# A change to a kernel

A Trainium2 kernel in raw Bass. Each change is traced through the code before it is run; then its result is given, and at the end why.

## The inputs

From the reference program:

~~~python
kernel_name = 'mk_adj_resnorm_d2_adj_r2_dfec11'
_drawn_inputs = setup_inputs
def setup_inputs(seed: int=0):
    np.random.seed(seed)
    _w = jnp.asarray
    def _rec_inputs():
        import jax
        import jax.numpy as jnp
        _gk = jax.random.key(seed)
        x = -0.000929 + 1 * jax.random.normal(jax.random.fold_in(_gk, 1), (4096, 128), jnp.float32)
        _a = jax.random.bernoulli(jax.random.fold_in(_gk, 2), 0.000976562, (4096, 4096))
        _a = jnp.logical_or(_a, jnp.swapaxes(_a, -1, -2))
        _a = jnp.logical_or(_a, jnp.eye(4096, dtype=bool))
        adj = _a.astype(jnp.int32)
        return (x, adj)
    x, adj = _rec_inputs()
    def _L0_gnn_setup():
        import jax, jax.numpy as jnp
        import numpy as np
        NEG_INF = -9000000000000000.0
        ALPHA = 0.2
        key = jax.random.key(seed)
        k1, k2, k3, k4 = jax.random.split(key, 4)
        N, F_IN, H, D = (4096, 128, 4, 32)
        h = jax.random.normal(k1, (N, F_IN), dtype=jnp.float32)
        adj = jax.random.randint(k2, (N, N), 0, 2, dtype=jnp.int32)
        W = jax.random.normal(k3, (F_IN, H * D), dtype=jnp.float32) * (1.0 / np.sqrt(F_IN))
        a = jax.random.normal(k4, (1, H, 2 * D), dtype=jnp.float32)
        return {'h': h, 'adj': adj, 'W': W, 'a': a}
    _L0_gnn_all = _L0_gnn_setup()
    _L0_gnn_in = {k: v for k, v in _L0_gnn_all.items() if k in ('W', 'a')}
    del _L0_gnn_all
    def _L1_gnn_setup():
        import jax, jax.numpy as jnp
        import numpy as np
        EPS = 1e-07
        MAX_NORM = 1.0 - 0.001
        ALPHA = 0.2
        NEG_INF = -9000000000000000.0
        def _proj(x, max_norm=MAX_NORM):
            norm = jnp.clip(jnp.linalg.norm(x, axis=-1, keepdims=True), EPS)
            return jnp.where(norm > max_norm, x / norm * max_norm, x)
        def _logmap0(x):
            norm = jnp.clip(jnp.linalg.norm(x, axis=-1, keepdims=True), EPS, 1.0 - EPS)
            return jnp.arctanh(norm) * x / norm
        def _expmap0(v):
            norm = jnp.clip(jnp.linalg.norm(v, axis=-1, keepdims=True), EPS)
            return jnp.tanh(norm) * v / norm
        key = jax.random.key(seed)
        k1, k2, k3 = jax.random.split(key, 3)
        N, D = (6144, 128)
        x = jax.random.normal(k1, (N, D), dtype=jnp.float32) * 0.01
        adj = jax.random.randint(k2, (N, N), 0, 2, dtype=jnp.int32)
        a = jax.random.normal(k3, (2 * D, 1), dtype=jnp.float32) * 0.2
        a = _proj(a, 0.9)
        return {'x': x, 'adj': adj, 'a': a}
    _L1_gnn_all = _L1_gnn_setup()
    _L1_gnn_in = {k: v for k, v in _L1_gnn_all.items() if k in ('a',)}
    del _L1_gnn_all
    return {'x': x, 'adj': adj, 'L0_gnn_W': _L0_gnn_in['W'], 'L0_gnn_a': _L0_gnn_in['a'], 'L1_gnn_a': _L1_gnn_in['a']}
def setup_inputs(seed=0):
    import zlib
    import numpy as np
    out = dict(_drawn_inputs(seed))
    spreads = {}
    factors = {}
    for name, (base, spread) in spreads.items():
        noise = np.random.default_rng([zlib.crc32(name.encode()), seed]).standard_normal(out[name].shape)
        drawn = base * np.exp(spread * noise) if base else spread * noise
        out[name] = jnp.asarray(drawn.astype(out[name].dtype))
    for name, factor in factors.items():
        out[name] = (out[name] * factor).astype(out[name].dtype)
    return out
~~~

## The kernel

This version passes the check below. Parts that the changes do not touch are left out, as marked.

~~~python
import concourse.bass as bass
from concourse import mybir
from contextlib import ExitStack
F32, BF16, FP8, I32, U8, U16 = (mybir.dt.float32, mybir.dt.bfloat16, mybir.dt.float8e4, mybir.dt.int32, mybir.dt.uint8,
                                mybir.dt.uint16)
ALU = mybir.AluOpType
ACT = mybir.ActivationFunctionType
AXX = mybir.AxisListType.X
P = 128
SLOPE = 0.2
NEG_INF = 9.0e15
EPS = 1e-7
# ... lines 13 to 22 left out
class Chain:
    def __init__(self, engine, semaphore):
        self.engine, self.semaphore, self.count = engine, semaphore, 0
    def post(self, instruction):
        self.count += 1
        instruction.then_inc(self.semaphore, 1)
        return self.count
    def need(self, count):
        self.engine.wait_ge(self.semaphore, count)
    def __call__(self, instruction):
        self.need(self.post(instruction))
def newton_root(step, root, square, scratch):
# ... lines 35 to 38 left out
    step(e.tensor_tensor(root, root, scratch, ALU.add))
    step(e.tensor_scalar(root, root, 0.5, None, ALU.mult))
def over(ap, tiles, width):
    return ap.rearrange("p (t o) -> p t o", o=1).broadcast_to([P, tiles, width])
def two_layer_gat(nc, x, adj, W, a0, a1, out):
    N, F = x.shape
    H, D = a0.shape[1], a0.shape[2] // 2
# ... lines 46 to 52 left out
    CT = 8
    C = CT * P
    NC = T // CT
    JU = 4
    UH = T // JU
    U = H * UH
    NB = CT // 2
    SLOTS, ABOVE_SLOTS = 6, 2
    K0 = D + 1
    K1 = F + 1
# ... lines 63 to 76 stand in the diff
    QUARTERS = 4
# ... lines 78 to 84 stand in the diff
            return range(0)
        n, k = last - first + 1, u - first
        return range(k * Q // n, (k + 1) * Q // n)
    RT = 4
    R = RT * P
    NR = T // RT
    GT = 8
# ... lines 92 to 95 left out
    EARLY = T - CT
    score_rows = nc.dram_tensor("score_rows", (2 * H, N), F32, kind="Internal").ap()
# ... lines 98 to 100 left out
    masks_kept = nc.dram_tensor("masks_kept", (NC, P, PAIRS, C // 2), I32, kind="Internal").ap()
    ctx = ExitStack()
    with ctx:
        def sb(name, shape, dt=F32, where=ctx):
            return where.enter_context(nc.sbuf_tensor(name, shape, dt))
        def sem(name):
            return ctx.enter_context(nc.semaphore(name))
        def sems(*names):
            return [sem(n) for n in names]
        ident = sb("ident", [P, P])
        feat = sb("feat", [P, T, F])
        a1_spread = sb("a1_spread", [P, 2, F])
        scores = sb("scores", [P, T, 2 * H])
        var = sb("var", [P, T])
        dots = sb("dots", [P, 2, T])
        flag = sb("flag", [1, 1], I32)
        bank = [ctx.enter_context(nc.psum_tensor(f"bank{i}", [P, BANK], F32)) for i in range(8)]
        fast = ExitStack()
        odd = sb("odd", [P, 8], F32, fast)
        odd_row = sb("odd_row", [1, P], F32, fast)
        empties = sb("empties", [P, T], F32, fast)
        lift = sb("lift", [P, H, T], F32, fast)
        neg_d, above_d, below_d = (sb(n, [P, H, T], F32, fast) for n in ("neg_d", "above_d", "below_d"))
        stats = sb("stats", [P, CT, 6], F32, fast)
        mean_var = sb("mean_var", [P, CT, 2], F32, fast)
        inverse = sb("inverse", [P, CT], F32, fast)
        moving = sb("moving", [P, T, H, W0], BF16, fast)
        masks = sb("masks", [P, 2, T * C], FP8, fast)
        ring = sb("ring", [P, SLOTS + ABOVE_SLOTS, JU * C], FP8, fast)
        adj_tiles = sb("adj_tiles", [P, AHEAD, N], FP8, fast)
        s_rows = sb("s_rows", [P, 2, C], F32, fast)
        ident_b = sb("ident_b", [P, P], BF16, fast)
        evac = sb("evac", [P, CT, 2, K0], F32, fast)
        mixed = sb("mixed", [P, CT, K0], F32, fast)
        first_part = sb("first_part", [P, T * K0], F32, fast)
        second_part = sb("second_part", [P, T * K0], F32, fast)
        attended = first_part[:, 0:CT * F].rearrange("p (t f) -> p t f", f=F)
        work = second_part[:, 0:CT * F].rearrange("p (t f) -> p t f", f=F)
        parts0 = [part[:, :].rearrange("p (t k) -> p t k", k=K0) for part in (first_part, second_part)]
        idle = masks[:, 1, :].bitcast(F32)
        featT = idle[:, 0:N]
        values = idle[:, N:2 * N].rearrange("p (t f) -> p t f", f=F)
        spare = masks[:, 0, :].bitcast(F32)[:, 6 * C:8 * C]
        proj = spare[:, 0:F + 2 * H]
        wa = spare[:, 256:256 + 2 * F].rearrange("p (k h d) -> p k h d", k=2, h=H)
# ... lines 146 to 149 left out
        turned_scores = masks[0:T, 0, :].bitcast(F32)[:, 4 * C:5 * C].rearrange("t (k p) -> t k p", k=2 * H)
# ... lines 151 to 191 left out
        fast_close = dict(
            work=of_ring(RT, F).rearrange("p (t f) -> p t f", f=F),
            result=of_ring(2, RT, F).rearrange("p (y t f) -> p y t f", y=2, f=F),
            small=of_ring(8, RT).rearrange("p (k t) -> p k t", t=RT),
            stats=of_ring(RT, 6).rearrange("p (t k) -> p t k", k=6),
            mean_var=of_ring(RT, 2).rearrange("p (t k) -> p t k", k=2))
# ... lines 198 to 208 left out
        x_in = sems(*(f"x_in{k}" for k in range(XPARTS)))
        small_in, ident_zero, ident_ready, ones_ready, ident_b_ready = sems(
            "small_in", "ident_zero", "ident_ready", "ones_ready", "ident_b_ready")
        a_spread, dve_steps, proj_ready, weights_ready, transposed, T_copied, projected, taken = sems(
            "a_spread", "dve_steps", "proj_ready", "weights_ready", "transposed", "T_copied", "projected", "taken")
        s_spread, s_first, scores_turned, scores_copied, exp_given, scores_out, values_out = sems(
            "s_spread", "s_first", "scores_turned", "scores_copied", "exp_given", "scores_out", "values_out")
        cast_asked, cast_given, side_done, a1_taken, turned, turned_out, kept = sems(
            "cast_asked", "cast_given", "side_done", "a1_taken", "turned", "turned_out", "kept")
        quarter_in = sems("quarter_in0", "quarter_in1")
        adj_in = sems(*(f"adj_in{k}" for k in range(AHEAD)))
        s_in = sems("s_head_in0", "s_head_in1")
        s_read_act, s_read_dve = sems("s_read_act", "s_read_dve")
# ... lines 222 to 227 stand in the diff
        cast1_asked, cast1_given, moving1_ready = sems("cast1_asked", "cast1_given", "moving1_ready")
        mask_in = sems("mask_in0", "mask_in1")
        s_run_in = sems("s_run_in0", "s_run_in1")
        signs1_ready, below1_ready, group_ready, tile_ready, pair_taken, last_above = sems(
            "signs1_ready", "below1_ready", "group_ready", "tile_ready", "pair_taken", "last_above")
        check_loaded = sems(*(f"check_loaded{n}" for n in range(CB)))
        check_done, odd_ready, odd_in, flag_ready = sems("check_done", "odd_ready", "odd_in", "flag_ready")
        turn_bank = [bank[4 + i] for i in range(4)]
        class Closing:
            def __init__(self, name, work, result, small, stats, mean_var, inv_std):
                self.work, self.result, self.small, self.stats, self.mean_var = work, result, small, stats, mean_var
                self.inv_std = inv_std
                self.asked, self.given, self.ready = sems(f"{name}_asked", f"{name}_given", f"{name}_ready")
                self.stored = sems(f"{name}_stored0", f"{name}_stored1")
                self.turns, self.answers, self.stores = 0, 0, [0, 0]
            def dve(self, step, v, e, lo=0, hi=RT):
                dve, y, tiles = step.engine, e % 2, hi - lo
                raw2, raw, scratch, norm, gain, big, root = (self.small[:, k, lo:hi] for k in range(7))
                work, result = self.work[:, lo:hi, :], self.result[:, y, lo:hi, :]
                before = self.turns
                self.turns += 3
                step(dve.tensor_tensor(work, v, v, ALU.mult))
                dve.reduce_sum(raw2, work, axis=AXX).then_inc(self.asked, 1)
# ... lines 251 to 277 left out
                dve.tensor_scalar(raw2, self.mean_var[:, lo:hi, 1], LN_EPS, None, ALU.add).then_inc(self.asked, 1)
# ... lines 279 to 285 left out
            def dve_tile(self, step, v, e, t):
                dve, y = step.engine, e % 2
                raw2, raw, scratch, norm, gain, quarter, root = (self.small[:, k, t:t + 1] for k in range(7))
                work, result = self.work[:, t, :], self.result[:, y, t, :]
# ... lines 290 to 292 left out
                dve.reduce_sum(raw2, work, axis=AXX).then_inc(self.asked, 1)
# ... lines 294 to 317 left out
                dve.tensor_scalar(raw2, self.mean_var[:, t, 1:2], LN_EPS, 0.25, ALU.add, ALU.mult).then_inc(self.asked, 1)
# ... lines 319 to 352 left out
        def roots_ask(step, rows, lo, hi, asked):
            dve = step.engine
            step(dve.tensor_scalar(rows[:, 0, lo:hi], var[:, lo:hi], LN_EPS, None, ALU.add))
            dve.tensor_scalar(rows[:, 1, lo:hi], var[:, lo:hi], float(F), None, ALU.mult).then_inc(asked, 1)
        def logs_ask(step, rows, inv_std, lo, hi, asked):
# ... lines 358 to 365 left out
            dve.tensor_scalar(minus, norm, -1.0, 1.0, ALU.mult, ALU.add).then_inc(asked, 1)
# ... lines 367 to 373 left out
        def gains(step, rows, inv_std, lo, hi, d1, s1, ready):
# ... lines 375 to 384 left out
            dve.tensor_tensor(d1[:, lo:hi], dots[:, 1, lo:hi], ratio, ALU.mult)
            dve.tensor_tensor(s1[:, lo:hi], dots[:, 0, lo:hi], ratio, ALU.mult).then_inc(ready, 1)
        def hidden_sum(step, source, work, c):
            dve = step.engine
            flat = lambda ap: ap.rearrange("p t f -> p (t f)")
            mine = feat[:, c * CT:(c + 1) * CT, :]
            step(dve.scalar_tensor_tensor(out=flat(work), in0=flat(work), scalar=1.0, in1=flat(mine),
                                          op0=ALU.min, op1=ALU.add))
            return step.post(dve.scalar_tensor_tensor(out=flat(work), in0=flat(source), scalar=0.0, in1=flat(work),
                                                      op0=ALU.max, op1=ALU.add))
        def moments(step, work, stats):
            for t in range(CT):
                last = step.engine.bn_stats(stats[:, t, 0:6], work[:, t, :])
            return step.post(last)
        def centre(step, work, stats, mean_var, c):
            dve = step.engine
            for t in range(CT):
                last = dve.bn_aggr(mean_var[:, t, :], stats[:, t, 0:6])
            step(last)
            dve.tensor_copy(var[:, c * CT:(c + 1) * CT], mean_var[:, :, 1])
            return step.post(dve.tensor_tensor(feat[:, c * CT:(c + 1) * CT, :], work,
                                               mean_var[:, :, 0:1].broadcast_to([P, CT, F]), ALU.subtract))
        def dot(step, work, c, k):
            dve = step.engine
# ... lines 409 to 414 stand in the diff
                pool.dma_start(quarter[:, k % 2, :].rearrange("p (q r n) -> p q r n", r=2, n=C)[:, q, :, :],
                               adj_blocks[:, q, :, k * C:(k + 1) * C]).then_inc(quarter_in[k % 2], 16)
        def load_adj(pool, c, t):
            pool.dma_start(adj_tiles[:, t % AHEAD, :], adj_blocks[:, c * (CT // 2) + t // 2, t % 2, :])\
                .then_inc(adj_in[t % AHEAD], 16)
        def turn_quarter(pe, k):
            pe.wait_ge(quarter_in[k % 2], 16 * NB * (k // 2 + 1))
            src = quarter[:, k % 2, :].rearrange("p (t n) -> p t n", n=C).bitcast(BF16)
            for m in range(CT // 2):
                n = k * (CT // 2) + m
# ... lines 425 to 431 left out
                last.then_inc(turned, 1)
        def take_quarter(act, k, some=range(CT // 2)):
            for m in some:
                n = k * (CT // 2) + m
                act.wait_ge(turned, n + 1)
# ... lines 437 to 440 left out
        def turn_group(pe, c, q):
            t = q // QT
            if q % QT == 0:
                pe.wait_ge(adj_in[t % AHEAD], 16 * ((c - 1) * (CT // AHEAD) + t // AHEAD + 1))
            pe.wait_ge(turned_out, c * Q + (q - 3))
# ... lines 446 to 450 left out
            last.then_inc(turned, 1)
        def take_group(act, c, q):
            t, j = q // QT, (q % QT) * GQ
            act.wait_ge(turned, c * Q + (q + 1))
# ... lines 455 to 458 left out
        def weigh_values(dve, h):
            for b in range(2):
                dve.wait_ge(exp_given, b + 1)
# ... lines 462 to 466 left out
                dve.tensor_copy(parts0[b][:, :, D:K0], weight).then_inc(cast_asked, 1)
        def take_high(dve, h):
            for b in range(2):
                dve.wait_ge(cast_given, 4 * h + b + 1)
                dve.tensor_tensor(parts0[b], parts0[b], all_columns[:, :, h, b, 0, :], ALU.subtract).then_inc(cast_asked, 1)
# ... lines 472 to 491 left out
        def wait_slot(engine, c, u):
            n = c * U + u - SLOTS
            if n >= 0:
                engine.wait_ge(unit_done, n + 1)
# ... lines 496 to 499 left out
        def wait_s(engine, c, u):
            h = u // UH
            if c == 0 and h < 2:
                engine.wait_ge(s_first, 2 * (h + 1))
            else:
                engine.wait_ge(s_in[h % 2], c * 32 + 16 * (h // 2))
        def act_unit(act, c, u):
# ... lines 507 to 517 left out
            if g == UH - 1:
                act.wait_ge(signs_ready, act_count(c, u + 1))
                act.sem_inc(s_read_act, 1)
# ... lines 521 to 529 left out
        def dve_unit(dve, c, u):
# ... lines 531 to 539 left out
            if c == 0 and h == 0 and g % 2 == 0:
                dve.wait_ge(turned_out, (g // 2 + 1) * (Q // QUARTERS))
            elif c > 0 and u == 0:
                dve.wait_ge(turned_out, (c + 1) * Q)
# ... lines 544 to 547 left out
            else:
                dve.wait_ge(compared, dve_count(c, u + 1))
                dve.tensor_tensor(below, below, m, ALU.bitwise_and).then_inc(done, 1)
                if all(ON_ACT[c * U + u + 1:c * U + (h + 1) * UH]):
                    dve.sem_inc(s_read_dve, 1)
# ... lines 553 to 558 left out
        def pe_unit(pe, c, u):
# ... lines 560 to 562 left out
            pe.wait_ge(unit_ready, c * U + (u + 1))
            below = below_slot(c, u)
            for t in range(CT):
                b, at = t // 2, (t % 2) * W0
                if g == 0 and t % 2 == 0 and (c > 0 or h > 0):
                    pe.wait_ge(acc_taken, c * (H * NB) + ((h - 1) * NB + b + 1))
                for k in range(JU):
                    j = g * JU + k
                    mine = slice(t * P, (t + 1) * P)
                    of_below = j_tile(below, k)[:, mine]
                    if DIRECT[c * U + u]:
                        of_all = j_tile(masks[:, c % 2, :], j)[:, mine]
                        weighed = ((of_all, 0, PARTS * K0), (of_below, 0, W0))
                    else:
                        weighed = ((j_tile(above_slot(c, u), k)[:, mine], 0, PARTS * K0), (of_below, PARTS * K0, W0))
# ... lines 578 to 581 left out
                if g == UH - 1 and t % 2 == 1:
                    last.then_inc(acc_ready, 1)
                elif t == CT - 1:
                    last.then_inc(unit_done, 1)
# ... lines 586 to 610 stand in the diff
        def weigh_group(dve, g):
            sides = early_sides if g < 2 else late_sides
            js = slice(g * GT, (g + 1) * GT)
            for b in range(2):
                if g % 2 == 1:
                    dve.wait_ge(moving1_ready, 2 * g)
                dve.tensor_tensor(sides[b][:, :, 0:F], feat[:, js, :], over((above_w1, below_w1)[b][:, js], GT, F), ALU.mult)
                dve.tensor_copy(sides[b][:, :, F:K1], (above_d1, below_d1)[b][:, js].rearrange("p (t o) -> p t o", o=1))\
                    .then_inc(cast1_asked, 1)
        def take_high1(dve, g):
            sides = early_sides if g < 2 else late_sides
            for b in range(2):
                dve.wait_ge(cast1_given, 4 * g + b + 1)
                dve.tensor_tensor(sides[b], sides[b], moving_part(g, b, 0), ALU.subtract).then_inc(cast1_asked, 1)
        def take_middle1(dve, g):
            sides = early_sides if g < 2 else late_sides
            for b in range(2):
                dve.wait_ge(cast1_given, 4 * g + 2 + b + 1)
                dve.tensor_tensor(moving_part(g, b, 2), sides[b], moving_part(g, b, 1), ALU.subtract)\
# ... lines 630 to 635 left out
        def signs(act, e, g):
            y = e % 2
            if g == 0:
# ... lines 639 to 641 left out
                elif e == 1:
                    act.wait_ge(unit_done, NC * U)
# ... lines 644 to 648 left out
        def split_group(dve, e, g):
# ... lines 650 to 656 left out
            mine, here = words(below, g * GT, GT), words(above, g * GT, GT)
# ... lines 658 to 669 left out
        def finish_run(step, e, lo=0, hi=RT):
            dve = step.engine
            dve.wait_ge(pair_taken, e * RT + hi)
            mine = slice(e * RT + lo, e * RT + hi)
            dve.wait_ge(exp1_given, 4 if e < EARLY // RT else 8)
            flat = evac1[:, lo:hi, :, :].rearrange("p t b k -> p (t b) k")
            step(dve.tensor_tensor(flat, flat, over(factors1[:, mine, :].rearrange("p t b -> p (t b)"), 2 * (hi - lo), K1),
                                   ALU.mult))
            mixed, inverse, attended = mixed1[:, lo:hi, :], inverse1[:, lo:hi], attended1[:, lo:hi, :]
# ... lines 679 to 682 left out
        def finish_tile(step, t):
            dve = step.engine
            e = NR - 1
            mine = e * RT + t
            above, below, mixed, inverse, attended = (evac1[:, t, 0, :], evac1[:, t, 1, :], mixed1[:, t, :],
# ... lines 688 to 729 left out
        def raise_flag(step):
# ... lines 731 to 738 left out
            flat = scores[:, :, :].rearrange("p t k -> p (t k)")
# ... lines 740 to 781 left out
        x_again, g_steps, g_elu_asked, g_elu_given, hidden_done, d_stored = sems(
            "x_again", "g_steps", "g_elu_asked", "g_elu_given", "hidden_done", "d_stored")
        g_roots_asked, g_roots_given, g_logs_asked, g_logs_given, g_scores = sems(
# ... lines 785 to 792 left out
        class General:
            def __init__(self, layer, heads, width, s_of):
                self.heads, self.width, self.s_of = heads, width, s_of
                self.loaded, self.adj_in, self.adj_used, self.chain, self.masked, self.expd = sems(
                    *(f"g_{n}{layer}" for n in ("loaded", "adj_in", "adj_used", "chain", "masked", "expd")))
                self.turned, self.turned_out, self.sums, self.normed, self.given = sems(
                    *(f"g_{n}{layer}" for n in ("turned", "turned_out", "sums", "normed", "given")))
            def load(self, sp, d_rows_dram, values_dram):
                heads = self.heads
                sp.dma_start(d_rows[:, 0:heads, :], d_rows_dram.rearrange("(o h) n -> o h n", o=1)
                             .broadcast_to([P, heads, N])).then_inc(self.loaded, 16)
# ... lines 804 to 810 left out
            def wait_loaded(self, engine):
                engine.wait_ge(self.loaded, 32 if self.heads > 1 else 16)
            def dve(self, dve):
# ... lines 814 to 816 left out
                with dve.Fori(0, PAIRS) as iq:
                    for r in range(2):
# ... lines 819 to 823 left out
                        for h in range(heads):
# ... lines 825 to 836 left out
                            dve.tensor_tensor(e_rows[:, :], e_rows[:, :], away[:, :], ALU.add).then_inc(self.chain, 1)
                            dve.wait_ge(self.chain, c + 4)
                            dve.reduce_max(rowwise[:, 0:1], e_rows[:, :], axis=AXX).then_inc(self.chain, 1)
# ... lines 840 to 842 left out
                            dve.reciprocal(rowwise[:, 3:4], rowwise[:, 2:3]).then_inc(self.normed, 1)
                            for n in range(B):
                                dve.wait_ge(self.turned, q * B + (n + 1))
# ... lines 846 to 857 left out
            def pe(self, pe):
                heads, width = self.heads, self.width
                self.wait_loaded(pe)
                with pe.Fori(0, T) as it:
                    for h in range(heads):
                        q = it * heads + h
                        pe.wait_ge(self.expd, q + 1)
                        def turn(n):
# ... lines 866 to 869 left out
                            last.then_inc(self.turned, 1)
# ... lines 871 to 885 left out
        general_closing = Closing("g_close", work=g_work1, result=g_result, small=g_small, stats=g_stats,
                                  mean_var=g_mean_var[:, 0:RT, :], inv_std=g_inv_std)
        def flagged(engine):
            return engine.If(engine.value_load(flag[0:1, 0:1], min_val=0, max_val=1) > 0)
        def general_sync(sp):
            sp.dma_start(paired(feat[:, :, :]), x_rows).then_inc(x_again, 16)
# ... lines 892 to 941 left out
        with nc.Block() as block:
            @block.sync
            def _(sp):
# ... lines 945 to 956 left out
                def keep(c):
                    sp.wait_ge(turned_out, (c + 1) * Q)
# ... lines 959 to 974 left out
                sp.wait_ge(kept, 16 * NC)
                sp.wait_ge(unit_done, (NC - 1) * U)
# ... lines 977 to 979 left out
                sp.wait_ge(s_read_act, (NC - 1) * H + 3)
                sp.wait_ge(s_read_dve, (NC - 1) * H + 3)
                load_s1(sp, 0)
                load_s1(sp, 1)
                sp.wait_ge(unit_done, NC * U)
# ... lines 985 to 1000 left out
                with flagged(sp):
                    sp.sem_inc(fast_over, 1)
                    general_sync(sp)
            @block.gpsimd
            def _(pool):
# ... lines 1006 to 1013 left out
                load_quarter(pool, 0)
                pool.wait_ge(x_in[XPARTS - 1], 16)
                load_quarter(pool, 1)
# ... lines 1017 to 1029 stand in the diff
                        pool.wait_ge(check_done, k - CB + 2)
                    if k == 0:
                        pool.wait_ge(kept, 16 * NC)
                        pool.wait_ge(factors_asked, 2)
                    pool.dma_start(check_in[k % CB], kept_flat[k // (CHECKS // NC), :, (k % (CHECKS // NC)) * CHECK:
                                                               (k % (CHECKS // NC) + 1) * CHECK]).then_inc(check_loaded[k % CB], 16)
            @block.tensor
            def _(pe):
# ... lines 1038 to 1043 left out
                def turn_x(n):
# ... lines 1045 to 1048 left out
                    for t in range(4 * n, 4 * n + 4):
                        last = pe.transpose(bank[n % 2][:, (t % 4) * P:(t % 4 + 1) * P], feat[:, t, :], ident[:, :])
# ... lines 1051 to 1089 left out
                for e in range(NR):
                    if e < 2:
                        if e == 0:
                            pe.wait_ge(acc_taken, NC * H * NB)
# ... lines 1094 to 1134 left out
            def _(act):
# ... lines 1136 to 1146 left out
                act.activation(above_d[:, :, :], by_head(0), ACT.Exp).then_inc(exp_given, 1)
                act.activation(below_d[:, :, :], by_head(0), ACT.Exp, scale=SLOPE).then_inc(exp_given, 1)
                act.activation(lift[:, :, :], by_head(H), ACT.Exp, scale=1.0 - SLOPE).then_inc(exp_given, 1)
# ... lines 1150 to 1161 left out
                for c in range(NC):
                    for u in range(U):
# ... lines 1164 to 1184 left out
                        for q in groups_at(c, u - LAG):
                            if q == 0 and c == 0:
                                act.wait_ge(side_done, 2 * H)
                                act.wait_ge(values_out, 16)
                            elif q == 0:
# ... lines 1190 to 1205 stand in the diff
                            if u == 25:
                                round_part1(act, 0, 1)
                            if u == 28:
                                round_part1(act, 1, 0)
# ... lines 1210 to 1214 left out
                elu_exp(act, NC - 1)
# ... lines 1216 to 1241 left out
            def _(dve):
# ... lines 1243 to 1249 left out
                dve.reduce_sum(proj[:, F + H:F + 2 * H], wa[:, 0, :, :], axis=AXX).then_inc(proj_ready, 1)
# ... lines 1251 to 1255 left out
                for n in range(T // 2):
                    dve.wait_ge(projected, n + 1)
                    two = bank[2 + n % 2][:, 0:2 * (F + 2 * H)].rearrange("p (t k) -> p t k", t=2)
                    dve.tensor_copy(values[:, 2 * n:2 * n + 2, :], two[:, :, 0:F])
                    dve.tensor_copy(scores[:, 2 * n:2 * n + 2, :], two[:, :, F:F + 2 * H]).then_inc(taken, 1)
                dve.wait_ge(taken, T // 2)
                step(dve.tensor_scalar(neg_d[:, :, :].rearrange("p h t -> p t h"), scores[:, :, 0:H], -1.0, None, ALU.mult))
# ... lines 1263 to 1267 left out
                def close_piece(c, n):
                    if n == 0:
                        dve.wait_ge(elu_given, c + 1)
                        summed_at[0] = hidden_sum(step, attended, work, c)
                    elif n == 1:
                        step.need(summed_at[0])
                        summed_at[0] = moments(step, work, stats)
                    elif n == 2:
                        step.need(summed_at[0])
                        summed_at[0] = centre(step, work, stats, mean_var, c)
                    else:
# ... lines 1279 to 1284 stand in the diff
                    dve.tensor_scalar(rows[:, 0, lo:hi], s1[:, lo:hi], 0.0, None, ALU.min)
                    dve.tensor_scalar(rows[:, 1, lo:hi], s1[:, lo:hi], 0.0, None, ALU.max).then_inc(factors_asked, 1)
                    dve.wait_ge(exp1_given, 4 * n + 2)
                    ratio = rows[:, 11, lo:hi]
                    dve.tensor_tensor(above_w1[:, lo:hi], above_d1[:, lo:hi], ratio, ALU.mult)
                    step(dve.tensor_tensor(below_w1[:, lo:hi], below_d1[:, lo:hi], ratio, ALU.mult))
                for c in range(NC):
# ... lines 1292 to 1298 stand in the diff
                                    take_middle(dve, 2)
                                weigh_values(dve, {0: 1, 3: 2, 5: 3}[u])
                            if u in (1, 4, 6):
                                take_high(dve, {1: 1, 4: 2, 6: 3}[u])
                            if u in (2, 7):
# ... lines 1304 to 1324 stand in the diff
                            if u == 22:
                                take_high1(dve, 0)
                            if u == 24:
                                take_middle1(dve, 0)
                            if u == 25:
                                dve.wait_ge(unit_done, (NC - 1) * U + 2 * UH)
                                weigh_group(dve, 1)
                            if u == 27:
                                take_high1(dve, 1)
# ... lines 1334 to 1340 stand in the diff
                step.need(summed_at[0])
                roots_ask(step, rows, EARLY, T, roots_asked)
                dve.wait_ge(unit_done, NC * U)
                weigh_group(dve, 2)
                close_piece(NC - 1, 3)
# ... lines 1346 to 1348 left out
                close_piece(NC - 1, 4)
                take_middle1(dve, 2)
                step.need(summed_at[0])
# ... lines 1352 to 1416 left out
~~~

## The check

Each version is built for the chip and then run in the instruction-level simulator with its race detector on. The run must end, and the outputs must be finite and agree with the reference within bounds. A version can fail by a data race, a semaphore race, a deadlock, NaN or inf, wrong values, a read of memory that it has not written, or a refusal by the build. The simulator fills memory that was never written with NaN and refuses most reads of bytes that still belong to an earlier tile.

## Change 1, to the kernel above

~~~diff
--- before.py
+++ after.py
@@ -63,14 +63,14 @@
     W0 = 2 * PARTS * K0
     ON_ACT = [who == "A" for who in
               "VAVAAVAA" "AVAVAAVA" "AVAVAAVA" "AVAVAAVA"
-              "AVAAVAAA" "AVAAVAAA" "AVAAVAAA" "AVAAVAAA"
-              "AVAAVAAA" "AVAAVAAA" "AVAAVAAA" "AVAAVAAA"
-              "AVAAVAAA" "AVAAVAAA" "AVAAVAAA" "AAAAVAAA"]
+              "AVAVAAVA" "AVAAVAAA" "AVAVAAVA" "AVAAVAAA"
+              "AVAVAAVA" "AVAAVAAA" "AVAVAAVA" "AVAAVAAA"
+              "AVAVAAVA" "AVAAVAAA" "AVAAVAAA" "AAAAVAAA"]
     DIRECT = [how == "D" for how in
               "DDDDDDDD" "DD-D----" "DD-D----" "DD-D----"
-              "DD------" "DD------" "DD------" "DD------"
-              "DD------" "DD------" "DD------" "DD------"
-              "DD-DD-D-" "DD-DD-D-" "DD-DD-D-" "DD-D-D--"]
+              "D-------" "D-------" "D-------" "D-------"
+              "D-------" "D-------" "D-------" "D-------"
+              "DD-DD-D-" "DD-D--D-" "DD-D--D-" "DD-D-D--"]
     GQ = 8
     QT = PAIRS // GQ
     Q = CT * QT
@@ -78,7 +78,7 @@
     AHEAD = 4
     LAG = 4
     TAKE_AT = 1
-    PIECES_AT = [3, 4, 5, 6, 11, 13]
+    PIECES_AT = [11, 12, 15, 17]
     def groups_at(c, u):
         first, last = (12, 27) if c == 0 else (6, 27)
         if not first <= u <= last or c + 1 == NC:
@@ -222,6 +222,9 @@
         signs_ready, compared, below_ready, unit_ready, unit_done, acc_ready, acc_taken = sems(
             "signs_ready", "compared", "below_ready", "unit_ready", "unit_done", "acc_ready", "acc_taken")
         elu_asked, elu_given = sems("elu_asked", "elu_given")
+        pool_steps, mixed_taken, hidden_ready, moments_ready, dot_weighed, dot_summed, heads_divided, inverted = sems(
+            "pool_steps", "mixed_taken", "hidden_ready", "moments_ready", "dot_weighed", "dot_summed", "heads_divided",
+            "inverted")
         roots_asked, roots_given, logs_asked, logs_given, scores1_ready, factors_asked, exp1_given, scores1_out = sems(
             "roots_asked", "roots_given", "logs_asked", "logs_given", "scores1_ready", "factors_asked", "exp1_given",
             "scores1_out")
@@ -409,6 +412,43 @@
             a = a1_spread[:, k:k + 1, :].broadcast_to([P, CT, F])
             step(dve.tensor_tensor(work, feat[:, c * CT:(c + 1) * CT, :], a, ALU.mult))
             return step.post(dve.reduce_sum(dots[:, k, c * CT:(c + 1) * CT], work, axis=AXX))
+        def hidden_on_pool(step, c):
+            step.engine.wait_ge(elu_given, c + 1)
+            flat = lambda ap: ap.rearrange("p t f -> p (t f)")
+            mine = feat[:, c * CT:(c + 1) * CT, :]
+            pool = step.engine
+            step(pool.tensor_scalar(flat(work), flat(work), 1.0, None, ALU.min))
+            step(pool.tensor_tensor(flat(work), flat(work), flat(mine), ALU.add))
+            step(pool.tensor_scalar(flat(attended), flat(attended), 0.0, None, ALU.max))
+            pool.tensor_tensor(flat(work), flat(attended), flat(work), ALU.add).then_inc(hidden_ready, 1)
+            pool.wait_ge(hidden_ready, c + 1)
+        def centre_on_pool(step, c):
+            pool = step.engine
+            pool.wait_ge(moments_ready, c + 1)
+            step(pool.tensor_tensor(feat[:, c * CT:(c + 1) * CT, :], work, mean_var[:, :, 0:1].broadcast_to([P, CT, F]),
+                                    ALU.subtract))
+        def weigh_dot_on_pool(step, c, k):
+            pool = step.engine
+            if k == 1:
+                pool.wait_ge(dot_summed, 2 * c + 1)
+            a = a1_spread[:, k:k + 1, :].broadcast_to([P, CT, F])
+            pool.tensor_tensor(work, feat[:, c * CT:(c + 1) * CT, :], a, ALU.mult).then_inc(dot_weighed, 1)
+        def moments_of(step, c):
+            dve = step.engine
+            dve.wait_ge(hidden_ready, c + 1)
+            for t in range(CT):
+                last = dve.bn_stats(stats[:, t, 0:6], work[:, t, :])
+            return step.post(last)
+        def means_of(step, c):
+            dve = step.engine
+            for t in range(CT):
+                last = dve.bn_aggr(mean_var[:, t, :], stats[:, t, 0:6])
+            last.then_inc(moments_ready, 1)
+            dve.wait_ge(moments_ready, c + 1)
+            dve.tensor_copy(var[:, c * CT:(c + 1) * CT], mean_var[:, :, 1])
+        def sum_dot(dve, c, k):
+            dve.wait_ge(dot_weighed, 2 * c + k + 1)
+            dve.reduce_sum(dots[:, k, c * CT:(c + 1) * CT], work, axis=AXX).then_inc(dot_summed, 1)
         fast_closing = Closing("close", inv_std=inv_std, **fast_close)
         def load_quarter(pool, k):
             for q in range(NB):
@@ -586,25 +626,38 @@
             if g == UH - 1:
                 pe.wait_ge(acc_ready, c * (H * NB) + (h + 1) * NB)
                 pe.sem_inc(unit_done, 1)
-        def take_head(step, c, h):
-            dve = step.engine
+        def take_banks(dve, c, h):
+            if c * H + h > 0:
+                dve.wait_ge(mixed_taken, c * H + h)
             for b in range(NB):
                 dve.wait_ge(acc_ready, c * (H * NB) + (h * NB + b + 1))
                 parts = bank[b][:, 0:2 * W0].rearrange("p (m q k) -> p m k q", q=PARTS, k=K0)
                 dve.tensor_reduce(evac[:, 2 * b:2 * b + 2, :, :].rearrange("p t b k -> p (t b) k"), parts, axis=AXX,
                                   op=ALU.add).then_inc(acc_taken, 1)
-            dve.wait_ge(acc_taken, c * (H * NB) + (h + 1) * NB)
+        def invert(dve, c, h):
+            dve.wait_ge(mixed_taken, c * H + h + 1)
+            dve.reciprocal(inverse[:, :], mixed[:, :, D]).then_inc(inverted, 1)
+        def divide_head(step, c, h):
+            engine = step.engine
+            engine.wait_ge(acc_taken, c * (H * NB) + (h + 1) * NB)
+            if h == 0:
+                engine.wait_ge(exp_given, 3)
             mine = slice(c * CT, (c + 1) * CT)
-            step(dve.tensor_tensor(evac[:, :, 0, :], evac[:, :, 0, :], over(lift[:, h, mine], CT, K0), ALU.mult))
-            step(dve.tensor_tensor(mixed[:, :, :], evac[:, :, 1, :], evac[:, :, 0, :], ALU.subtract))
+            step(engine.tensor_tensor(evac[:, :, 0, :], evac[:, :, 0, :], over(lift[:, h, mine], CT, K0), ALU.mult))
+            engine.tensor_tensor(mixed[:, :, :], evac[:, :, 1, :], evac[:, :, 0, :], ALU.subtract).then_inc(mixed_taken, 1)
+            engine.wait_ge(mixed_taken, c * H + h + 1)
             if h == 0:
-                dve.tensor_scalar(empties[:, mine], mixed[:, :, D], 0.0, 2.0, ALU.is_equal, ALU.mult)
-            step(dve.reciprocal(inverse[:, :], mixed[:, :, D]))
-            last = dve.tensor_tensor(attended[:, :, h * D:(h + 1) * D], mixed[:, :, 0:D], over(inverse[:, :], CT, D), ALU.mult)
+                engine.tensor_scalar(empties[:, mine], mixed[:, :, D], 0.0, 2.0, ALU.is_equal, ALU.mult)
+            if c == NC - 1 and h == H - 1:
+                step(engine.reciprocal(inverse[:, :], mixed[:, :, D]))
+            else:
+                engine.wait_ge(inverted, c * H + h + 1)
+            last = engine.tensor_tensor(attended[:, :, h * D:(h + 1) * D], mixed[:, :, 0:D], over(inverse[:, :], CT, D),
+                                        ALU.mult)
             if h == H - 1:
                 last.then_inc(elu_asked, 1)
             else:
-                step.post(last)
+                step(last)
         def elu_exp(act, c):
             act.wait_ge(elu_asked, c + 1)
             act.activation(work, attended, ACT.Exp).then_inc(elu_given, 1)
@@ -1017,13 +1070,33 @@
                 for k in range(2, QUARTERS):
                     pool.wait_ge(turned, (k - 1) * (Q // QUARTERS))
                     load_quarter(pool, k)
-                for c in range(1, NC):
-                    for t in range(CT):
-                        if c == 1 and t < AHEAD:
-                            pool.wait_ge(turned, (QUARTERS - 1 + t // 2) * (Q // QUARTERS))
-                        else:
-                            pool.wait_ge(turned, c * Q + (t - AHEAD + 1) * QT)
-                        load_adj(pool, c, t)
+                step = Chain(pool, pool_steps)
+                for t in range(AHEAD):
+                    pool.wait_ge(turned, (QUARTERS - 1 + t // 2) * (Q // QUARTERS))
+                    load_adj(pool, 1, t)
+                for c in range(NC):
+                    for u in range(U):
+                        if u % UH == TAKE_AT and u > UH:
+                            divide_head(step, c, u // UH - 1)
+                        if c > 0:
+                            if u == TAKE_AT:
+                                divide_head(step, c - 1, H - 1)
+                            if u == 7:
+                                hidden_on_pool(step, c - 1)
+                            if u == 12:
+                                centre_on_pool(step, c - 1)
+                                weigh_dot_on_pool(step, c - 1, 0)
+                            if u == 14:
+                                weigh_dot_on_pool(step, c - 1, 1)
+                        for q in groups_at(c, u):
+                            t = q // QT
+                            if q % QT == QT - 1 and t + AHEAD < CT:
+                                pool.wait_ge(turned, (c + 1) * Q + (t + 1) * QT)
+                                load_adj(pool, c + 1, t + AHEAD)
+                            elif q % QT == QT - 1 and c + 2 < NC:
+                                pool.wait_ge(turned, (c + 1) * Q + (t + 1) * QT)
+                                load_adj(pool, c + 2, t + AHEAD - CT)
+                pool.sem_inc(heads_divided, 1)
                 pool.wait_ge(unit_done, NC * U)
                 for k in range(CHECKS):
                     if k >= CB:
@@ -1190,16 +1263,16 @@
                                 act.wait_ge(unit_done, c * U)
                                 act.wait_ge(kept, c * 16)
                             take_group(act, c + 1, q)
-                        if c > 0 and u == 4:
+                        if c > 0 and u == 7:
                             elu_exp(act, c - 1)
                         if c == NC - 1:
-                            if u == 15:
+                            if u == 16:
                                 act.wait_ge(roots_asked, 1)
                                 act.activation(rows[:, 2:4, 0:EARLY], rows[:, 0:2, 0:EARLY], ACT.Sqrt).then_inc(roots_given, 1)
-                            if u == 17:
+                            if u == 18:
                                 act.wait_ge(logs_asked, 1)
                                 act.activation(rows[:, 8:10, 0:EARLY], rows[:, 8:10, 0:EARLY], ACT.Ln).then_inc(logs_given, 1)
-                            if u == 20:
+                            if u == 21:
                                 late_exp(act, 0)
                             if u == 23:
                                 round_part1(act, 0, 0)
@@ -1279,6 +1352,14 @@
                         step.need(summed_at[0])
                         summed_at[0] = dot(step, work, c, n - 3)
                 summed_at = [0]
+                def piece(c, n):
+                    if n == 0:
+                        summed_at[0] = moments_of(step, c)
+                    elif n == 1:
+                        step.need(summed_at[0])
+                        means_of(step, c)
+                    else:
+                        sum_dot(dve, c, n - 2)
                 def late_weights(n):
                     lo, hi = (0, EARLY) if n == 0 else (EARLY, T)
                     dve.wait_ge(scores1_ready, n + 1)
@@ -1292,7 +1373,9 @@
                     for u in range(U):
                         dve_unit(dve, c, u)
                         if u % UH == TAKE_AT and u > UH:
-                            take_head(step, c, u // UH - 1)
+                            take_banks(dve, c, u // UH - 1)
+                        if u % UH == TAKE_AT + 1 and u > UH:
+                            invert(dve, c, u // UH - 1)
                         if c == 0:
                             if u in (0, 3, 5):
                                 if u == 5:
@@ -1304,21 +1387,23 @@
                                 take_middle(dve, {2: 1, 7: 3}[u])
                         else:
                             if u == TAKE_AT:
-                                take_head(step, c - 1, H - 1)
-                            if u in PIECES_AT[:5]:
-                                close_piece(c - 1, PIECES_AT.index(u))
+                                take_banks(dve, c - 1, H - 1)
+                            if u == TAKE_AT + 1:
+                                invert(dve, c - 1, H - 1)
+                            if u in PIECES_AT:
+                                piece(c - 1, PIECES_AT.index(u))
                         if c == NC - 1:
-                            if u == 12:
+                            if u == 14:
                                 roots_ask(step, rows, 0, EARLY, roots_asked)
-                            if u == 14:
+                            if u == 16:
                                 dve.wait_ge(roots_given, 1)
                                 logs_ask(step, rows, inv_std, 0, EARLY, logs_asked)
-                            if u == 16:
+                            if u == 18:
+                                dve.wait_ge(dot_summed, 2 * (NC - 1))
                                 dve.wait_ge(logs_given, 1)
                                 gains(step, rows, inv_std, 0, EARLY, d1, s1, scores1_ready)
-                            if u == 19:
+                            if u == 20:
                                 late_weights(0)
-                            if u == 20:
                                 dve.wait_ge(kept, 16 * (NC - 1))
                                 dve.wait_ge(unit_done, (NC - 1) * U)
                                 weigh_group(dve, 0)
@@ -1334,7 +1419,9 @@
                             if u == 30:
                                 take_middle1(dve, 1)
                 split_group(dve, 0, 0)
-                take_head(step, NC - 1, H - 1)
+                take_banks(dve, NC - 1, H - 1)
+                dve.wait_ge(heads_divided, 1)
+                divide_head(step, NC - 1, H - 1)
                 split_group(dve, 0, 1)
                 for n in range(3):
                     close_piece(NC - 1, n)
~~~

### Trace

1. The diff, in order.
- ON_ACT and DIRECT change in chunks 1 to 3; they feed `ring`, the above slots and several counts.
- PIECES_AT goes from six entries to four.
- Eight new semaphores.
- New pool helpers touch `work`, `attended`, `feat`, `mean_var` and `a1_spread`. New DVE helpers touch `stats`, `mean_var`, `var` and `dots`.
- take_head becomes take_banks, invert and divide_head (`evac`, `mixed`, `inverse`, `empties`, `attended`).
- The gpsimd loop is rewritten around `adj_tiles` and `heads_divided`.
- ACT moves elu_exp, Sqrt, Ln and late_exp. DVE moves pieces, roots, logs, gains and late_weights. The tail is split.

2. Constants: T=32, CT=8, NC=4, UH=8, U=32, NB=4, H=4, PAIRS=16, QT=2, Q=16, EARLY=24.

3. Does the new load loop issue the same DMAs under the same waits? The old wait for load (c', t') was `c' * Q + (t' - 3) * 2`. The new branch with c'=c+1, t'=t+4 waits `(c+1)*16 + (t+1)*2`, which is equal. The branch with c'=c+2, t'=t-4 formerly meant (c+2)*16+(t-7)*2 = (c+1)*16+2t+2, again equal. Trip c=0 (q is u-12) loads (1,4..7) and (2,0..3); c=1 loads (2,4..7) and (3,0..3); c=2 loads (3,4..7) only, since `c + 2 < NC` fails; c=3 has no groups. Together with the four loads up front, all 24 are present in order.

4. Can a divide hold back a load that PE needs? PE's own schedule of groups is left out; ACT takes them with a lag of 4, so PE is taken to issue group q near its unit. In c=0 the load (1,4) goes at u=13 behind divide(0,0), which needs DVE unit 10, while q=8 comes at u=20. Load (1,6) at u=17 sits behind divide(0,1), which needs DVE's invert at 18; its use is at u=24. In c=1 the pool stops at u=14 for the `dot_summed` posted at DVE unit 15; load (2,6) follows and is wanted near u=23. No cycle appears.

5. Handshake per head. take_banks(c,h) waits `mixed_taken` c*4+h, acc_taken rises to c*16+4h+4, pool scales `evac`, posts mixed_taken c*4+h+1, DVE inverts and posts `inverted` c*4+h+1, and pool multiplies. First trip: (0,0) skips the wait, pool at u=9 waits acc_taken 4 and exp_given 3, then DVE inverts at u=10. Middle: (1,0) waits mixed_taken 4, posted by divide(0,3) at pool c=1 u=1. Last on pool: (3,2), with inverted 15 from DVE unit 26.

6. Is `inverse` overwritten too soon? invert for the next head waits a mixed_taken posted after `step(last)`. For h=3 the last write has only `elu_asked`, but the pool then passes `step.engine.wait_ge(elu_given, c + 1)` at u=7, before the next mixed write at u=9. `mixed` is covered by the same waits, and DVE's read of it by the wait on `inverted`.

7. The tail: take_banks(3,3) waits mixed_taken 15. DVE then waits `heads_divided` 1, incremented behind the pool's waited step, and itself makes mixed_taken 16. Two engines increment that semaphore, but every pool increment precedes heads_divided, so value 16 has one meaning. The reciprocal is on DVE here through the `c == NC - 1 and h == H - 1` branch, so the pool never issues one.

8. Are `attended` and `work` free at the pool's first write? They alias first_part and second_part, which DVE uses in c=0 through take_middle at u=7. The pool's write at u=9 follows acc_taken 4, incremented by DVE's later in-order instructions; the Trainium skill gives VectorE a strict FIFO queue. ACT's first two casts of parts0 for each head are answered by the `cast_given` waits in take_high; take_middle's body is left out.

9. Hidden sum. Old: min(work,1)+feat, then max(attended,0)+work. New: the same in four pool instructions, each waited before its dependent. The in-place max on `attended` comes after elu_given, so ACT has read it. `step` supplies the order among the four, and the hidden_ready wait holds what the pool issues after them.

10. Pieces, c=1: DVE u=11 waits hidden_ready 1, u=12 needs the bn_stats post and posts moments_ready 1, pool u=12 centres with a waited step and multiplies into `work` (dot_weighed 1), DVE u=15 sums (dot_summed 1), pool u=14 resumes and posts dot_weighed 2, DVE u=17 posts dot_summed 2. For c=3 the last value is 6, matching `dve.wait_ge(dot_summed, 2 * (NC - 1))` before gains.

11. Does ACT's next exp overwrite `work` while DVE sums dot 1? elu_asked for chunk c follows acc_taken of head 3, which DVE posts after u=17's reduce in its FIFO. The order is transitive and holds. DVE's moments read precedes moments_ready likewise.

12. `var` at c=3: the copy at u=12 carries no semaphore and roots_ask reads it at u=14, on the same engine. A same-engine read after write needs a wait, so is there one between? Units 13 and 14 intervene; unit 13 is ACT-signed and not DIRECT, so DVE should AND, wait on its own result, then form above. Those lines of dve_unit are left out, though `below_ready` exists for such a wait. A wait on a later DVE completion would cover the copy.

13. ACT against DVE in c=3: asked at 14, Sqrt at ACT 16, DVE waits at 16 and asks logs, Ln at ACT 18, gains at DVE 18. ACT units 16 and 18 need slots freed by units 10 and 12, already past on DVE. late_weights at DVE 20 waits for late_exp at ACT 21, whose slot needs unit 15. No cycle. weigh_group(0) right after it reads weights closed by `step(...below_w1...)`.

14. Patterns: every string has eight letters and every head keeps a V, so `s_read_dve` rises once a head; each ends in A. DIRECT selects which masks are weighed, and so whether an above slot is formed, with algebraically equal sums. The above-slot waits are left out.

15. `empties` is now written by the pool without a post; the (3,0) write precedes heads_divided and DVE's flag reading. `a1_spread` is read by the pool after moments_ready from DVE, which inherits DVE's earlier waits. No pool operand is in PSUM: the banks are still read by DVE's tensor_reduce. All new pool operands are fp32 in SBUF. Of the 256 semaphores on the core some are reserved, and the full total cannot be formed.

16. Weighing: no printed line leads to a failure. The riskiest new access is the pool's sharing of `work` with ACT and DVE, closed by dot_weighed, dot_summed and the acc_taken wait in divide_head. The remaining doubt is the unposted `var` copy before roots_ask, which rests on unseen waits in dve_unit. The forecast is that the version passes.

Verdict before the run: it passes the check (chance of passing: 80 in 100).

### Result

The version passed the check. It also gave the right result on a Trainium2 chip.

## Why change 1 passed

A near version was refused by the build:

~~~text
AssertionError: tensor_tensor on nc.gpsimd: divide with in0 dt.float32, in1 dt.float32 and out dt.float32 has no Pool-engine datapath: with a floating-point out the Pool engine runs only pow, or add, subtract and mult on floating-point inputs (neuron-cc: NCC_IBIR766 "the Pool engine only supports pow/add/subtract/mult for float TensorTensor", or NCC_IXCG966 / NCC_IXCG083 when in0 is a 32- or 64-bit integer); use nc.vector.tensor_tensor
  line 1496, in kernel: two_layer_gat(nc, *args)
  line 1054, in two_layer_gat: @block.gpsimd
  line 1078, in _: divide_head(step, c, u // UH - 1)
  line 651, in divide_head: step(engine.tensor_tensor(inverse[:, :], whole[:, :], mixed[:, :, D], ALU.divide))
~~~

From that version to this one (the hunks that bear on the fault; 4 others are left out):

~~~diff
--- before.py
+++ after.py
@@ -133,5 +133,4 @@
         evac = sb("evac", [P, CT, 2, K0], F32, fast)
         mixed = sb("mixed", [P, CT, K0], F32, fast)
-        whole = sb("whole", [P, CT], F32, fast)
         first_part = sb("first_part", [P, T * K0], F32, fast)
         second_part = sb("second_part", [P, T * K0], F32, fast)
@@ -224,6 +223,7 @@
             "signs_ready", "compared", "below_ready", "unit_ready", "unit_done", "acc_ready", "acc_taken")
         elu_asked, elu_given = sems("elu_asked", "elu_given")
-        pool_steps, mixed_taken, hidden_ready, moments_ready, dot_weighed, dot_summed, heads_divided = sems(
-            "pool_steps", "mixed_taken", "hidden_ready", "moments_ready", "dot_weighed", "dot_summed", "heads_divided")
+        pool_steps, mixed_taken, hidden_ready, moments_ready, dot_weighed, dot_summed, heads_divided, inverted = sems(
+            "pool_steps", "mixed_taken", "hidden_ready", "moments_ready", "dot_weighed", "dot_summed", "heads_divided",
+            "inverted")
         roots_asked, roots_given, logs_asked, logs_given, scores1_ready, factors_asked, exp1_given, scores1_out = sems(
             "roots_asked", "roots_given", "logs_asked", "logs_given", "scores1_ready", "factors_asked", "exp1_given",
@@ -635,4 +635,7 @@
                 dve.tensor_reduce(evac[:, 2 * b:2 * b + 2, :, :].rearrange("p t b k -> p (t b) k"), parts, axis=AXX,
                                   op=ALU.add).then_inc(acc_taken, 1)
+        def invert(dve, c, h):
+            dve.wait_ge(mixed_taken, c * H + h + 1)
+            dve.reciprocal(inverse[:, :], mixed[:, :, D]).then_inc(inverted, 1)
         def divide_head(step, c, h):
             engine = step.engine
@@ -649,5 +652,5 @@
                 step(engine.reciprocal(inverse[:, :], mixed[:, :, D]))
             else:
-                step(engine.tensor_tensor(inverse[:, :], whole[:, :], mixed[:, :, D], ALU.divide))
+                engine.wait_ge(inverted, c * H + h + 1)
             last = engine.tensor_tensor(attended[:, :, h * D:(h + 1) * D], mixed[:, :, 0:D], over(inverse[:, :], CT, D),
                                         ALU.mult)
@@ -1069,5 +1072,4 @@
                     load_quarter(pool, k)
                 step = Chain(pool, pool_steps)
-                step(pool.memset(whole[:, :], 1.0))
                 for t in range(AHEAD):
                     pool.wait_ge(turned, (QUARTERS - 1 + t // 2) * (Q // QUARTERS))
@@ -1373,4 +1375,6 @@
                         if u % UH == TAKE_AT and u > UH:
                             take_banks(dve, c, u // UH - 1)
+                        if u % UH == TAKE_AT + 1 and u > UH:
+                            invert(dve, c, u // UH - 1)
                         if c == 0:
                             if u in (0, 3, 5):
@@ -1385,10 +1389,12 @@
                             if u == TAKE_AT:
                                 take_banks(dve, c - 1, H - 1)
+                            if u == TAKE_AT + 1:
+                                invert(dve, c - 1, H - 1)
                             if u in PIECES_AT:
                                 piece(c - 1, PIECES_AT.index(u))
                         if c == NC - 1:
-                            if u == 15:
+                            if u == 14:
                                 roots_ask(step, rows, 0, EARLY, roots_asked)
-                            if u == 17:
+                            if u == 16:
                                 dve.wait_ge(roots_given, 1)
                                 logs_ask(step, rows, inv_std, 0, EARLY, logs_asked)
~~~

The easiest place to break was the inversion that `divide_head` needs, since that function now runs on the Pool engine for every head but the last. The near version formed it there with `engine.tensor_tensor(inverse[:, :], whole[:, :], mixed[:, :, D], ALU.divide)`. The build's message states the deciding rule: with a floating-point output, a Pool `tensor_tensor` runs only pow, or add, subtract and mult on floating-point inputs. The skill pages give no such list.

Here `invert` puts the quotient on the Vector engine: `dve.reciprocal(inverse[:, :], mixed[:, :, D]).then_inc(inverted, 1)`. The `tensor_tensor` calls left on the Pool are mult, subtract and add. The last head takes `engine.reciprocal`, but there `engine` is the Vector engine.

The move adds a round trip, closed on both sides. `dve.wait_ge(mixed_taken, c * H + h + 1)` holds the read of `mixed`, and `engine.wait_ge(inverted, c * H + h + 1)` holds the multiply. For head (0,0) both waits are for 1; for (3,2), the Pool's last, both are for 15. At (3,3) `heads_divided` orders all the Pool's compute work before the Vector engine divides the last head; the Pool issues only DMAs after it. Rewriting `inverse` is safe because the next `mixed_taken` follows the Pool's waited multiply, or, after head 3, the wait on `elu_given`. These orders come from the code.

The trace in hindsight. The forecast was right. Steps 5 to 7 decided it, with the counts 1, 4, 15 and 16 and the `inverted` handshake, all of which recount correctly. Step 7 saw that the Pool never issues the reciprocal. Step 15 checked the dtype and memory of Pool operands but not which arithmetic operations the Pool accepts, the very point on which the near version was refused; the pass settles it for those used. Step 4 assumed PE's group order, step 8 leaned on the left-out body of `take_middle`, step 12 guessed the waits in `dve_unit`, and step 14 left the above-slot waits open. The check found no race or deadlock in these places, which settles them for the checker; the chip run shows only a right result.

To carry over. When elementwise float work moves from the Vector engine to the Pool, check each `tensor_tensor` operation against pow, add, subtract and mult. If a quotient stays on the Vector engine, count the waits in both directions, including the last head and the reuse of the shared buffer.
